# A change to a kernel

A Trainium2 kernel in raw Bass. Each change is traced through the code before it is run; then its result is given, and at the end why.

## The inputs

From the reference program:

~~~python
kernel_name = 'mk_gnn_resnorm_d2_gnn_r8_10e588'
~~~

The reference program's inputs, by name, type and shape:

~~~text
x: float32 [2500, 256]
src: int32 [82500]
dst: int32 [82500]
edge_type_8: int32 [82500]
edge_weight1: float32 [82500, 1]
L0_gnn_basis: float32 [2, 8, 256, 256]
L0_gnn_coeff: float32 [2, 8, 8]
L0_gnn_bias: float32 [2, 256]
L1_gnn_W_in: float32 [256, 256]
L1_gnn_b_in: float32 [256]
L1_gnn_W_agg: float32 [3, 256, 256]
L1_gnn_W_self: float32 [3, 256, 256]
L1_gnn_b_hid: float32 [3, 256]
L1_gnn_W_out: float32 [256, 256]
L1_gnn_b_out: float32 [256]
~~~

## The kernel

This version passes the check below. Parts that the changes do not touch are left out, as marked.

~~~python
from contextlib import ExitStack
import concourse.bass as bass
from concourse import mybir
F32 = mybir.dt.float32
BF16 = mybir.dt.bfloat16
F32R = mybir.dt.float32r
U8 = mybir.dt.uint8
F16 = mybir.dt.float16
I32 = mybir.dt.int32
ALU = mybir.AluOpType
ACT = mybir.ActivationFunctionType
AX = mybir.AxisListType.X
N = 2500
D = 256
E = 82500
R = 8
T = 645
# ... lines 18 to 21 left out
TW = SW * TA
# ... lines 23 to 25 left out
NS = 8 * NB
JB = 20
PB = 125
CH = 500
# ... lines 30 to 39 stand in the diff
NSS = 8
AHEAD = 6
NR = 8
EARLY = 3
# ... lines 44 to 46 left out
WPE = 2
NP = 4
NV = 6
EPS = 1e-5
NCH = 123
# ... lines 52 to 56 left out
def apply_plan():
    plan = ({}, {})
    for l in range(2):
        for g in range(NW):
            end = min(TW * g + TW, T) - 1
            if l == 1 and g == NW - 1:
                continue
            first, by = (41, 1) if l == 0 and g == 0 else (end + 4, 2) if g < NW - 2 else (end + 3, 1)
            for k in range(10 if l == 0 else 14 if g < NW - 2 else 11):
                tile = end + 2 + (k + 1) // 2 if l == 0 and g == NW - 2 else first + by * k
# ... lines 67 to 76 left out
def chores_by(t):
    return min(NCH, sum(1 + (u % 3 == 0) if u < 40 else 1 - u % 2 for u in range(t + 1 - LAG)))
def row_plan(spans):
    plan = {}
    for j, (begin, tile) in enumerate(spans):
# ... lines 82 to 88 left out
SP_ROWS = row_plan([(SP_TILES[j - 1] - ROW_LEAD if j else 2, tile) for j, tile in enumerate(SP_TILES)])
ACT_ROWS = [row_plan(spans) for spans in ACT_SPANS]
POOLED = [n for n in range(2 * T) if n not in BY_ROWS]
PLACE = {n: p for p, n in enumerate(POOLED)}
# ... lines 93 to 101 left out
def unit_plan():
    plan = {}
    for gi in range(LASTG):
        first, by = (92 + 60 * gi, 6) if gi < 8 else (572, 3) if gi == 8 else (602, 2)
        for u in range(2 * NC):
            plan.setdefault(first + by * u, []).append((gi, u // 2, u % 2))
# ... lines 108 to 113 left out
OWN = {tile: u for u, tile in enumerate(OWN_TILES)}
LAST_CV = [(c, i) for i in range(3) for c in range(3)] + [(c, i) for c in (3, 4) for i in range(3)]
EARLY_CV = {634 + i: 95 + i for i in range(6)}
def block_of(gi, c, i):
    if gi < 9:
        return 10 * gi + 2 * c + i
    return 90 + c if gi < LASTG else 95 + LAST_CV.index((c, i))
# ... lines 121 to 123 left out
UNIT_TILE = {unit_of(gi_, c_, mo_): t_ for t_, us in UNITS.items() for gi_, c_, mo_ in us}
BLOCKS_AT = {}
for t_, us in UNITS.items():
# ... lines 127 to 132 stand in the diff
def program(nc, x, ramp, ramp_col, src_rows, srcT, dstT, etT, wT, large, small, basis, coeff, bias, W_in, b_in, W_agg, W_self,
            b_rows, W_out, b_out, out):
    def dram(name, shape, dt=F32):
        return nc.dram_tensor(name, shape, dt, kind="Internal").ap()
    H1 = dram("H1", (N + 1, D))
    X1 = dram("X1", (N, D))
    Ad = dram("Ad", (N + 16, NS), U8)
    T1, T2 = dram("T1", (N, R * D)), dram("T2", (N, R * D))
    H = [dram(f"H{i}_", (N, D)) for i in range(4)]
    Adb = Ad.rearrange("(o n) f -> o (n f)", o=1)
    with ExitStack() as ctx:
        def sb(n, s, d):
            return ctx.enter_context(nc.sbuf_tensor(n, s, d))
        def sem(name):
            return ctx.enter_context(nc.semaphore(name))
        size = {F32: 4, I32: 4, BF16: 2, F16: 2, U8: 1}
        def lay(reg, *items):
            off, got = 0, []
            for shape, dt in items:
                n = 1
                for s in shape:
                    n *= s
                nb = (n * size[dt] + 31) // 32 * 32
                assert off + nb <= reg.shape[1] * 4, (shape, off + nb)
                v = reg[:, off // 4:(off + nb) // 4]
                v = (v if dt == F32 else v.bitcast(dt))[:, 0:n]
                if len(shape) == 2:
                    v = v.rearrange("p (a b) -> p a b", b=shape[1])
                elif len(shape) == 3:
                    v = v.rearrange("p (a b c) -> p a b c", b=shape[1], c=shape[2])
                got.append(v)
                off += nb
            return got
# ... lines 166 to 168 left out
        iot = sb("iot", [128, 128], F32)
        iotN = sb("iotN", [128, NB], F16)
        ip = sb("ip", [128, 1], F32)
# ... lines 172 to 182 left out
        di = sb("di", [128, T], I32)
        si = sb("si", [128, T], I32)
        ei = sb("ei", [128, T], I32)
        ba = sb("ba", [128, NW], F32)
        bai = sb("bai", [128, NW], I32)
        pd1 = sb("pd1", [128, NW], F32)
        ba2 = sb("ba2", [128, NA], F32)
        ba2i = sb("ba2i", [128, NA], I32)
        pd2 = sb("pd2", [128, NA], F32)
        off = sb("off", [128, NA], I32)
        chk = sb("chk", [128, 16], F32)
# ... lines 194 to 199 stand in the diff
        GS = ei[:, 0:512].bitcast(F32).rearrange("p (s f) -> p s f", f=256)
        GS8 = ei[:, 0:512].bitcast(U8).rearrange("p (s f) -> p s f", f=4 * D)
        GA = di[:, 0:512].bitcast(F32).rearrange("p (s f) -> p s f", f=256)
        GA8 = di[:, 0:512].bitcast(U8).rearrange("p (s f) -> p s f", f=4 * D)
        row_at = ei[0:len(SP_TILES) + len(ACT_TILES), 512:640]
        mask = sb("mask", [128, NW], F32)
        df, sf, aq, offf, rowf = lay(hT[:, :, :].rearrange("p k n -> p (k n)"), *[((T,), F32)] * 3, ((NA,), F32), ((NB,), F32))
        with ExitStack() as inner:
            RX = inner.enter_context(nc.sbuf_tensor("RX", [128, 13808], F32))
# ... lines 209 to 214 stand in the diff
            ((NSS, 128), F32), ((2, 2048), F32), ((2, 16 * ZC), F32), ((2, 128), F32), ((2, 256), F32),
            ((2, 256), F32), ((2, 256), F32), ((2, 256), F32), ((2, 256), F32), ((2, 256), F32), ((N + 12,), U8))
        ZA = ZA.rearrange("p s (q c) -> p s q c", c=ZC)
        Dr = Nr.rearrange("p a b -> p (a b)")[:, 0:5 * CH].rearrange("p (s n) -> p s n", n=CH)
        diag = [v[:, k, h * 128:(h + 1) * 128] for v in (xw, xT) for k in range(2) for h in range(2)]
        with ExitStack() as inner:
            sagg = inner.enter_context(nc.sbuf_tensor("sagg", [128, 2, N], F32))
            D8 = inner.enter_context(nc.sbuf_tensor("D8", [128, 2, N + 12], U8))
# ... lines 223 to 228 stand in the diff
        sb("pad", [128, 1308], F32)
        Ah = [AhG[0:PB, h, :, :] for h in range(HALVES)] + [AhS[0:PB, h, :, :] for h in range(2 * NC - HALVES)]
        Ar = sb("Ar", [128, NR, CH], F32R)
# ... lines 232 to 236 left out
        bank = [ctx.enter_context(nc.psum_tensor(f"bank{i}", [128, 512], F32)) for i in range(8)]
        s_src0, s_src, s_dst, s_et, s_wgt, s_base, s_bas0, s_bas1, s_wts = (
            sem("s_" + n) for n in ("src0", "src", "dst", "et", "wgt", "base", "bas0", "bas1", "wts"))
# ... lines 240 to 242 left out
        s_ix, s_at = sem("s_ix"), sem("s_at")
        s_row, s_rowA = [sem("s_row0"), sem("s_row1")], [sem("s_rowA0"), sem("s_rowA1")]
        s_sel, s_sum = sem("s_sel"), sem("s_sum")
# ... lines 246 to 252 left out
        s_chore, s_diag, s_w1p, s_w1c = (sem("s_" + n) for n in ("chore", "diag", "w1p", "w1c"))
        s_hot, s_cnt, s_aw8, s_ad = (sem("s_" + n) for n in ("hot", "cnt", "aw8", "ad"))
# ... lines 255 to 258 left out
        s_part, s_acc, s_half, s_own, s_ownd, s_owns, s_fin = (
            sem("s_" + n) for n in ("part", "acc", "half", "own", "ownd", "owns", "fin"))
        s_ah = [sem(f"s_ah{h}") for h in range(2 * NC)]
        s_node, s_hi, s_lo = sem("s_node"), sem("s_hi"), sem("s_lo")
        s_arP, s_arA, s_arD, s_agg, s_mean, s_relu = (sem("s_" + n) for n in ("arP", "arA", "arD", "agg", "mean", "relu"))
        s_x1b = [sem(f"s_x1b{i}") for i in range(4)]
        s_bias, s_out, s_y = sem("s_bias"), sem("s_outp"), sem("s_y")
        s_o, s_po, s_od = sem("s_o"), sem("s_po"), [sem(f"s_od{i}") for i in range(4)]
# ... lines 267 to 272 stand in the diff
            e.dma_start(wgt[:, :], wT).then_inc(s_wgt, 16)
            e.wait_ge(s_bas0, 32)
            for i, w in enumerate([W_in, W_agg[0], W_self[0], W_agg[1], W_self[1], W_agg[2], W_self[2], W_out]):
                e.dma_start(wts[:, i, :, :], w.rearrange("(k p) o -> p k o", p=128)).then_inc(s_wts, 16)
            for t_, s_ in ((b1, bias[0:1, :]), (b2, bias[1:2, :]), (bo, b_out)):
                e.dma_start(t_[:, :], s_.to_broadcast([128, 256])).then_inc(s_wts, 16)
            e.dma_start(bT[:, :], b_in).then_inc(s_wts, 16)
        def act_setup(e):
            e.dma_start(si[:, 0:FIRST], srcT[:, 0:FIRST]).then_inc(s_src0, 16)
            e.dma_start(si[:, FIRST:T], srcT[:, FIRST:T]).then_inc(s_src, 16)
            e.dma_start(ba2i[:, :], small.to_broadcast([128, NA])).then_inc(s_base, 16)
            e.dma_start(bai[:, :], large.to_broadcast([128, NW])).then_inc(s_base, 16)
            e.dma_start(ip[:, :], ramp_col).then_inc(s_iota, 16)
            e.dma_start(rowf, ramp.to_broadcast([128, NB])).then_inc(s_iota, 16)
            e.dma_start(cf[:, :], coeff.to_broadcast([128, 128])).then_inc(s_bas0, 16)
            e.dma_start(bas0, basis[0].rearrange("b (k p) o -> p b k o", p=128)).then_inc(s_bas0, 16)
            e.dma_start(bas1, basis[1].rearrange("b (k p) o -> p b k o", p=128)).then_inc(s_bas1, 16)
        def rows_of(e, n, table, index):
            t, slot = n % T, PLACE[n] % NG
            k = edge_rows(t)
            e.indirect_dma_start(G[0:k, slot, :], None, table, bass.IndirectOffsetOnAxis(ap=index[0:k, t:t + 1], axis=0)).then_inc(
# ... lines 294 to 298 left out
        def dve_setup(e):
# ... lines 300 to 306 left out
            e.tensor_scalar(ba[:, :], ba[:, :], float(N - 128), None, ALU.min).then_inc(s_prep, 1)
            e.tensor_scalar(pd2[:, 0:1], ba2[:, NA - 1:NA], -1.0, float(N), ALU.mult, ALU.add).then_inc(s_prep, 1)
            e.wait_ge(s_prep, 4)
            e.memset(ba[:, 0:1], 0.0).then_inc(s_prep, 1)
            e.memset(ba[:, NW - 1:NW], float(N - 128)).then_inc(s_prep, 1)
# ... lines 312 to 314 left out
            e.tensor_tensor(offf[:, 0:nf].rearrange("p (w t) -> p w t", t=SW), ba2[:, 0:nf].rearrange("p (w t) -> p w t", t=SW),
                            ba[:, 0:NW - 1].unsqueeze(2).to_broadcast([128, NW - 1, SW]), ALU.subtract).then_inc(s_prep, 1)
            e.tensor_scalar(offf[:, nf:NA], ba2[:, nf:NA], ba[:, NW - 1:NW], None, ALU.subtract).then_inc(s_prep, 1)
            e.tensor_tensor(pd1[:, 1:NW], ba[:, 1:NW], ba[:, 0:NW - 1], ALU.subtract).then_inc(s_prep, 1)
            e.tensor_tensor(pd2[:, 1:NA], ba2[:, 1:NA], ba2[:, 0:NA - 1], ALU.subtract).then_inc(s_prep, 1)
# ... lines 320 to 322 left out
            e.tensor_tensor(c1[:, :].rearrange("p (w t) -> p w t", t=TA), df.rearrange("p (w t) -> p w t", t=TA),
                            ba2[:, :].unsqueeze(2).to_broadcast([128, NA, TA]), ALU.subtract).then_inc(s_prep, 1)
            e.tensor_tensor(aq[:, 0:T - 1], df[:, 1:T], df[:, 0:T - 1], ALU.subtract).then_inc(s_prep, 1)
            e.wait_ge(s_iota, 32)
            e.tensor_scalar(idn[:, :], rowf[:, 0:128], ip[:, 0:1], None, ALU.is_equal).then_inc(s_idn, 1)
# ... lines 328 to 337 left out
            for n, (_, v) in enumerate(low):
                e.tensor_scalar(chk[:, n:n + 1], chk[:, n:n + 1], -1.0, float(v), ALU.mult, ALU.add).then_inc(s_prep, 1)
            for n, (_, v) in enumerate(high):
                e.tensor_scalar(chk[:, 5 + n:6 + n], chk[:, 5 + n:6 + n], float(-v), None, ALU.add).then_inc(s_prep, 1)
# ... lines 342 to 344 left out
            e.scalar_tensor_tensor(c2[:, :], ei[:, :], 16.0, c1[:, :], ALU.mult, ALU.add).then_inc(s_prep, 1)
# ... lines 346 to 355 left out
        def dve_bases(e):
            e.tensor_copy(bai[:, :], ba[:, :]).then_inc(s_prep, 1)
            e.tensor_copy(off[:, :], offf).then_inc(s_prep, 1)
            e.tensor_scalar(ba2i[:, :], ba2[:, :], float(NS), None, ALU.mult).then_inc(s_prep, 1)
            e.tensor_scalar(pd1[:, 1:NW], pd1[:, 1:NW], -1.0, ip[:, 0:1], ALU.mult, ALU.add).then_inc(s_prep, 1)
            e.tensor_scalar(pd2[:, 1:NA], pd2[:, 1:NA], -8.0, None, ALU.mult).then_inc(s_prep, 1)
# ... lines 362 to 365 left out
        def pool_fast(e):
            e.wait_ge(s_src, 16)
            for p in range(FIRST, len(POOLED)):
                n = POOLED[p]
                e.wait_ge(s_sum, POOLED[p - NG] + 1)
# ... lines 371 to 389 left out
        def dve_weight(e, i):
            if i < 48 or i >= 59:
# ... lines 392 to 396 left out
                part = bank[5 if q else 1][:, :].rearrange("p (k o) -> p k o", o=256)
# ... lines 398 to 426 left out
        def dve_counts(e, a):
            for u in range(0 if a == 0 else a + 2, min(T, a + 3)):
# ... lines 429 to 436 left out
                e.tensor_scalar(Nr[:, u % NSL, :], iotN[:, :], bcol[:, u:u + 1], None, ALU.is_equal).then_inc(s_hot, 1)
# ... lines 438 to 446 left out
        def dve_own(e, u):
# ... lines 448 to 452 left out
            e.scalar_tensor_tensor(b, b, bT[:, 2 + mo:3 + mo], dg, ALU.add, ALU.mult).then_inc(s_ownd, 1)
            e.wait_ge(s_acc, own_acc(u))
            e.wait_ge(s_ownd, u + 1)
            e.tensor_tensor(o, b, o, ALU.add).then_inc(s_owns, 1)
        def dve_low(e, g):
# ... lines 458 to 460 left out
            e.scalar_tensor_tensor(hsP[:, g % NP, 1, :], post_bank(g)[:, 0:256], mask[:, g:g + 1], hsP[:, g % NP, 0, :].bitcast(F32),
                                   ALU.mult, ALU.subtract).then_inc(s_lo0, 1)
        def dve_unit(e, gi, c, mo):
# ... lines 464 to 467 left out
            else:
# ... lines 469 to 471 left out
                e.tensor_tensor(o, unit_bank(q)[:, 0:CH], o, ALU.add).then_inc(s_acc, 1)
        def dve_final(e, u):
# ... lines 474 to 479 left out
            e.tensor_tensor(agT[:, c % 2, mo, :], final_bank(u)[:, 0:CH], sagg[:, mo, c * CH:(c + 1) * CH], ALU.add).then_inc(s_fin, 1)
        def dve_post(e, l, g, k):
            s, gg = g % 2, l * NW + g
            if l == 0 and k == 9:
# ... lines 484 to 488 left out
                e.tensor_tensor(hw[:, s, :], Pg[:, s, :], b1[:, :], ALU.add).then_inc(s_hw, 1)
            if l == 1 and k == 9:
# ... lines 491 to 495 left out
                e.tensor_tensor(hw[:, s, :], Pg[:, s, :], b2[:, :], ALU.add).then_inc(s_hw, 1)
                e.wait_ge(s_xw[s], 16 * (g // 2 + 1))
                e.wait_ge(s_hw, gg + 1)
                e.tensor_tensor(hw[:, s, :], hw[:, s, :], xw[:, s, :], ALU.add).then_inc(s_res, 1)
# ... lines 500 to 503 left out
            if l == 1 and k == 10:
                e.wait_ge(s_std, g + 1)
                e.reciprocal(sm[:, s, 3:4], sm[:, s, 2:3]).then_inc(s_rec, 1)
                if g < 2:
                    e.wait_ge(s_h1, 16 * NW)
                    e.wait_ge(s_sum, T + FIX)
# ... lines 510 to 513 left out
                e.tensor_scalar(h1w[:, s, :], hw[:, s, :], sm[:, s, 0:1], sm[:, s, 3:4], ALU.subtract, ALU.mult).then_inc(s_x1, 1)
            if l == 1 and k == 13:
                dve_low(e, g)
        def dve_carry1(e, l, g):
# ... lines 518 to 520 left out
            e.tensor_scalar(Ew[:, s, :], iot[:, :], pd1[:, g:g + 1], None, ALU.is_equal).then_inc(s_carry1, 1)
        def dve_add(e, l, w):
# ... lines 523 to 530 left out
            e.wait_ge(s_sum, l * T + min(T, TA * w + TA))
            e.tensor_tensor(o, o, bank[2 + wg % 3][:, 0:256].rearrange("p (q c) -> p q c", c=16), ALU.add).then_inc(s_za, 1)
        def dve_select(e, v):
            u = v % T
            if v >= NSS:
                e.wait_ge(s_sum, v - NSS + 1)
# ... lines 537 to 543 stand in the diff
            e.wait_ge(s_fixi, 1)
            e.scalar_tensor_tensor(idxf, sf[:, 0:FIX], float(-N), lowm, ALU.add, ALU.mult).then_inc(s_fixi, 1)
            e.wait_ge(s_fixi, 3)
            e.tensor_scalar(siF, idxf, float(N), None, ALU.add).then_inc(s_fixi, 1)
        def dve_layer(e, l):
            for t in range(T + (TAIL if l == 0 else 2)):
                n = l * T + t
                for u in range((0 if l == 0 else AHEAD) if t == 0 else t + AHEAD - 1, min(T, t + AHEAD)):
                    dve_select(e, l * T + u)
# ... lines 553 to 558 stand in the diff
                    for u in range(AHEAD):
                        dve_select(e, T + u)
                    for u in range(FIX):
                        e.wait_ge(s_fixi, 4)
                        e.tensor_scalar(P[:, u, :], iot[:, :], srcB[:, u:u + 1], None, ALU.is_equal).then_inc(s_fixh, 1)
# ... lines 564 to 588 left out
        def act_diag(e, m_):
# ... lines 590 to 592 left out
            if m_ >= 8:
                e.wait_ge(s_w1p, m_ - 7)
            e.activation(diag[m_ % 8], idn[:, :], ACT.Copy, scale=cf[:, m_:m_ + 1]).then_inc(s_diag, 1)
        def act_weight(e, n):
            for m_ in range(0 if n == 0 else n + 6, min(8 * WPE, n + 7)):
                act_diag(e, m_)
            r, b = divmod(n, 8)
            if b == 7:
                e.wait_ge(s_w1p, n + 1)
                e.copy(W1[:, :, r * 256:(r + 1) * 256], bank[6 + r % 2][:, :].rearrange("p (k o) -> p k o", o=256)).then_inc(s_w1c, 1)
        def act_clear(e, l, g, k):
# ... lines 604 to 607 left out
            e.copy(o, zero[:, 0:1].to_broadcast([128, 4 * ZC])).then_inc(s_clear, 1)
        count_at = []
        def act_counts(e, a):
# ... lines 611 to 622 left out
            e.copy(Aw8[:, w % 4, :], bank[6 + w % 2][:, 0:NB]).then_inc(s_aw8, 1)
# ... lines 624 to 638 left out
        def act_block(e, n):
# ... lines 640 to 649 left out
            e.copy(ArP[:, n % NV, :], A8[:, g % NP, c * CH:(c + 1) * CH]).then_inc(s_cv, 1)
        def act_degree(e, b):
# ... lines 652 to 657 left out
            e.copy(Dr[0:PB, b % 5, :], Dg[q % 3][0:PB, b % 5 * CH:(b % 5 + 1) * CH]).then_inc(s_dcv, 1)
        def post_bank(g):
            return bank[1 if g < NW - 1 else 0]
        def act_post(e, l, g, k):
            s, gg = g % 2, l * NW + g
            if k == 7:
# ... lines 664 to 666 left out
                e.copy(Pg[:, s, :], bank[0][:, 0:256]).then_inc(s_pg, 1)
# ... lines 668 to 677 left out
            if l == 1 and k == 11:
# ... lines 679 to 681 left out
                e.copy(xT[:, s, :], post_bank(g)[:, 0:256]).then_inc(s_xT, 1)
            if l == 1 and k == 12:
# ... lines 684 to 689 left out
                if g == 0:
                    e.wait_ge(s_chore, NCH)
                e.wait_ge(s_hwin, g + 1)
                e.copy(hT[:, :, bass.ds(r, 128)], hwn[:, s, :].rearrange("p (k n) -> p k n", n=128)).then_inc(s_put, 1)
# ... lines 694 to 700 left out
        def act_fix(e, w):
            e.wait_ge(s_fixm, w + 1)
            if w > 1:
                e.wait_ge(s_sum, T + TA * (w - 1))
            e.copy(Cs[:, w % 2, :], bank[1 if w % 2 else 5][:, 0:128]).then_inc(s_fixc, 1)
        def act_layer(e, l):
            for t in range(T + (TAIL if l == 0 else 2)):
# ... lines 708 to 723 left out
                if l == 0 and LAG <= t < 8 * WPE + LAG:
# ... lines 725 to 728 left out
                if l == 1:
                    for b in BLOCKS_AT.get(t, []):
                        act_block(e, b)
                    if t in EARLY_CV:
# ... lines 733 to 738 stand in the diff
            e.wait_ge(s_diag, n + 1)
            e.matmul(bank[6 + r % 2][:, :], diag[n % 8], bas0[:, b, :, :].rearrange("p k o -> p (k o)"), start=(b == 0),
                     stop=(b == 7)).then_inc(s_w1p, 1)
# ... lines 742 to 754 left out
        def pe_apply(e, l, g, k):
            W = (W1, W2)[l]
            s, gg = g % 2, l * NW + g
            if k == 0:
                e.wait_ge(s_za, l * NA + min(NA, SW * (g + 1)))
                if l == 0 and g == 0:
                    e.wait_ge(s_chore, 48)
                    e.wait_ge(s_w1c, WPE)
                if l == 1 and g == 0:
                    e.wait_ge(s_chore, NCH)
                if gg > 0:
                    e.wait_ge(s_pg, gg)
            for q in range(2 * k, 2 * k + 2):
                c, r = divmod(q, 8)
                mm = e.matmul(bank[0][:, 0:256], ZA[:, s, q, 0:128], W[:, c, r * 256:(r + 1) * 256], start=(q == 0),
                              stop=(g == 0 and q == 15))
            if k == 7:
                if g > 0:
                    e.wait_ge(s_carry1, l * (NW - 1) + g)
                    mm = e.matmul(bank[0][:, 0:256], Ew[:, s, :], Pg[:, 1 - s, :], start=False, stop=True)
                mm.then_inc(s_prod, 1)
        def pe_post(e, g, k):
            s, tb = g % 2, post_bank(g)
            if k == 11:
# ... lines 779 to 783 left out
                for c in range(2):
                    mm = e.transpose(tb[:, c * 128:(c + 1) * 128], h1w[:, s, c * 128:(c + 1) * 128], idn[:, :])
                mm.then_inc(s_x1t, 1)
            if k == 12:
                e.wait_ge(s_xT, g + 1)
                for mo in range(2):
                    for c in range(2):
                        mm = e.matmul(tb[:, 256 + 128 * mo:384 + 128 * mo], wts[:, 0, c, mo * 128:(mo + 1) * 128],
                                      xT[:, s, c * 128:(c + 1) * 128], start=(c == 0), stop=(c == 1))
                mm.then_inc(s_win, 1)
            if k == 13:
                e.wait_ge(s_hwin, g + 1)
                for c in range(2):
                    mm = e.matmul(tb[:, 0:256], hwn[:, s, c * 128:(c + 1) * 128], wts[:, 1, c, :], start=(c == 0), stop=(c == 1))
                mm.then_inc(s_node0, 1)
        def pe_unit(e, gi, c, mo):
# ... lines 800 to 811 left out
            for i, g in enumerate(ws):
                n = block_of(gi, c, i)
                e.wait_ge(s_cv, n + 1)
                for part in range(2):
                    mm = e.matmul(unit_bank(q)[:, 0:CH], hsP[:, g % NP, part, mo * 128:(mo + 1) * 128], ArP[:, n % NV, :],
                                  start=(i + part == 0), stop=(i == len(ws) - 1 and part == 1))
            mm.then_inc(s_part, 1)
        def pe_own(e, u):
# ... lines 820 to 827 left out
            for k in range(2):
                mm = e.matmul(own_bank(u)[:, 0:CH], wts[:, 2, k, mo * 128:(mo + 1) * 128], hT[:, k, c * CH:(c + 1) * CH],
                              start=(k == 0), stop=(k == 1))
            mm.then_inc(s_own, 1)
        def pe_columns(e, c):
            e.wait_ge(s_dmax, c + 1)
            for j in range(4 * c, 4 * c + 4):
                mm = e.matmul(bank[6 + c % 2][0:PB, j - 4 * c:j - 4 * c + 1], degb[0:1, j * PB:(j + 1) * PB], onef[0:1, 0:1], start=True, stop=True)
            mm.then_inc(s_dcol, 1)
        def pe_half(e, i, u):
# ... lines 838 to 847 left out
            for part in range(2):
                mm = e.matmul(final_bank(u)[:, 0:CH], hsP[:, g % NP, part, mo * 128:(mo + 1) * 128], ArP[:, n % NV, :],
                              start=(i + part == 0), stop=False)
            mm.then_inc(s_half, 1)
        def pe_final(e, u):
# ... lines 853 to 857 left out
            for i in range(0 if u >= HALVES else 2, 3):
                g, n = GROUPS[LASTG][i], block_of(LASTG, c, i)
                e.wait_ge(s_cv, n + 1)
                for part in range(2):
                    mm = e.matmul(final_bank(u)[:, 0:CH], hsP[:, g % NP, part, mo * 128:(mo + 1) * 128], ArP[:, n % NV, :],
                                  start=(i + part == 0), stop=(i + part == 3))
            mm.then_inc(s_part, 1)
# ... lines 865 to 873 left out
        def pe_sums_of(e, l, t):
# ... lines 875 to 886 left out
            for c in range(2):
                if ahead:
                    e.matmul(bank[2 + wg % 3][:, c * 128:(c + 1) * 128], h1w[:, (NW - 1) % 2, c * 128:(c + 1) * 128], Cs[:, w % 2, :],
                             start=True, stop=False)
                for i in range(TA):
                    n, k = l * T + t - TA + 1 + i, edge_rows(t - TA + 1 + i)
                    if n in PLACE:
# ... lines 894 to 899 stand in the diff
                        if c == 0:
                            e.wait_ge(s_row[q % 2], 16 * 128 * (q // 2 + 1))
                    else:
                        q = ACT_TILES.index(n - l * T, ACT_FIRST[l])
                        rows = GA[:, q % 2, c * 128:(c + 1) * 128]
                        if c == 0:
                            e.wait_ge(s_rowA[q % 2], 16 * 128 * (q // 2 + 1))
                    mm = e.matmul(bank[2 + wg % 3][:, c * 128:(c + 1) * 128], rows,
                                  S[0:k, n % NSS, :], start=(i == 0 and not ahead), stop=(i == TA - 1))
                    if c == 1:
                        mm.then_inc(s_sum, 1)
        def pe_fix(e, w):
            if w == 0:
                e.wait_ge(s_chore, NCH)
# ... lines 914 to 917 left out
            for i in range(TA):
                u = TA * w + i
                mm = e.matmul(bank[1 if w % 2 else 5][:, 0:128], P[:, u, :], S[:, (T + u) % NSS, :], start=(i == 0),
                              stop=(i == TA - 1))
            mm.then_inc(s_fixm, 1)
        def pe_layer(e, l):
            for t in range(T + (TAIL if l == 0 else 2)):
# ... lines 925 to 932 left out
                for g, k in STEPS[l].get(t, []):
                    if k < 8:
                        pe_apply(e, l, g, k)
                    elif l == 1:
# ... lines 937 to 942 stand in the diff
                if l == 1:
                    for gi, c, mo in UNITS.get(t, []):
                        pe_unit(e, gi, c, mo)
# ... lines 946 to 961 left out
        def sp_load_x(e, g):
# ... lines 963 to 965 left out
            else:
                e.wait_ge(s_w1p, 8 * WPE)
            e.dma_start(xw[:, g % 2, :], x[bass.ds(r, 128), :]).then_inc(s_xw[g % 2], 16)
        def sp_zero_rows(e):
            e.wait_ge(s_zero, 2)
            e.dma_start(H1[LOW:N, :], h1w[:, 0, :]).then_inc(s_zrow, 16)
# ... lines 972 to 978 stand in the diff
            _, values = nc.values_load_multi_w_load_instructions(
                ei[row:row + 1, 512 + r:512 + r + ROW_AT], engines=[engine], min_val=0, max_val=(N - 1) * 4 * D,
                skip_runtime_bounds_check_because="indices are numbers of rows of the table")
            return values
        sp_at, act_at = [], []
        def sp_rows(e, l, t):
            table, many = bytes_of(x if l == 0 else H1), len(SP_TILES)
            for j, r in SP_ROWS.get(t, []):
# ... lines 987 to 991 left out
                if r == 0 and q > 1:
                    e.wait_ge(s_sum, (q - 2) // many * T + SP_TILES[(q - 2) % many] + 1)
                if r % ROW_AT == 0:
                    sp_at[:] = row_addresses(j, r, mybir.EngineType.SP)
                e.dma_start(GS8[r:r + 1, q % 2, :], table[0:1, bass.ds(sp_at[r % ROW_AT], 4 * D)]).then_inc(s_row[q % 2], 16)
        def act_rows(e, l, t):
            table = bytes_of(x if l == 0 else H1)
            for j, r in ACT_ROWS[l].get(t, []):
# ... lines 1000 to 1004 left out
                if r == 0 and q > 1:
                    e.wait_ge(s_sum, (T if q - 2 >= ACT_FIRST[1] else 0) + ACT_TILES[q - 2] + 1)
                if r % ROW_AT == 0:
                    act_at[:] = row_addresses(len(SP_TILES) + q, r, mybir.EngineType.Activation)
                e.dma_start(GA8[r:r + 1, q % 2, :], table[0:1, bass.ds(act_at[r % ROW_AT], 4 * D)]).then_inc(s_rowA[q % 2], 16)
        def sp_layer(e, l):
            if l == 0:
                sp_indices(e)
# ... lines 1013 to 1018 stand in the diff
                        e.wait_ge(s_h1w, g + 1)
                        sp_store(e, H1, g, h1w[:, g % 2, :], s_h1)
                    if l == 1 and k == 10:
# ... lines 1022 to 1030 left out
        def sp_load_rows(e, g):
            r = row_base(e, bai[0:1, g:g + 1], N - 128)
            if g == 0:
                e.wait_ge(s_prod, NW)
                e.wait_ge(s_chore, NCH)
                e.wait_ge(s_w1p, 8 * WPE)
# ... lines 1037 to 1041 left out
        def sp_load_degrees(e, q):
            c, first = q // 4, q % 4 * 5
# ... lines 1044 to 1047 left out
            e.dma_start(Dg[q % 3][0:PB, 0:N].rearrange("p (j n) -> p j n", n=CH),
                        Ad[first * PB:(first + 5) * PB, c * CH:(c + 1) * CH].rearrange("(j p) n -> p j n", p=PB)).then_inc(s_d8[q % 3], 16)
        def sp_load_half(e, h):
            c, first = h // 2, h % 2 * (JB // 2)
            e.dma_start(Ah[h], Ad[first * PB:(first + JB // 2) * PB, c * CH:(c + 1) * CH].rearrange("(j p) n -> p j n", p=PB)).then_inc(
# ... lines 1053 to 1066 left out
        def convert(e, n, on_act):
# ... lines 1068 to 1076 left out
            if on_act:
                e.copy(o, i_).then_inc(s_arA, 1)
# ... lines 1079 to 1089 left out
        def pe_node(e, l, j):
# ... lines 1091 to 1096 left out
            for k in range(2):
                mm = e.matmul(b[0:PB, 0:256], hT[:, k, j * PB:(j + 1) * PB], wts[:, 1 + 2 * l, k, :], start=(k == 0), stop=(k == 1))
            mm.then_inc(s_node, 1)
# ... lines 1100 to 1107 left out
        def dve_node(e, l, j):
            e.wait_ge(s_hi, (l - 1) * JB + j + 1)
            e.scalar_tensor_tensor(hs[0:PB, j, 1, :], bank[6 + j % 2][0:PB, 0:256], rdc[0:PB, j:j + 1], hs[0:PB, j, 0, :].bitcast(F32),
                                   ALU.mult, ALU.subtract).then_inc(s_lo, 1)
        def pe_aggregate(e, l, c, j):
# ... lines 1113 to 1126 left out
            for mo in range(2):
                for q in range(2):
                    mm = e.matmul(bank[bs[mo]][:, 0:CH], hs[0:PB, j, q, mo * 128:(mo + 1) * 128], Ar[0:PB, n % NR, :],
# ... lines 1130 to 1179 left out
        def pe_output(e, j):
# ... lines 1181 to 1187 left out
            for k in range(2):
                mm = e.matmul(out_bank(j)[0:PB, 0:256], hT[:, k, j * PB:(j + 1) * PB], wts[:, 7, k, :], start=(k == 0), stop=(k == 1))
# ... lines 1190 to 1241 left out
        def pe_mean_layers(e):
# ... lines 1243 to 1267 left out
            for l in (1, 2):
                for c in range(NC):
                    for j in range(JB):
# ... lines 1271 to 1274 left out
                        begun, _ = out_at(l, c, j)
# ... lines 1276 to 1280 left out
        def act_mean_layers(e):
# ... lines 1282 to 1310 left out
            for l in (1, 2):
                for c in range(NC):
                    for j in range(JB):
# ... lines 1314 to 1319 left out
                        begun, _ = out_at(l, c, j)
# ... lines 1321 to 1426 left out
        def pe_turned(e, src_):
            for k in range(2):
                mm = e.transpose(bank[2][:, k * 128:k * 128 + PB], src_[0:PB, k * 128:(k + 1) * 128], idn[0:PB, 0:PB])
# ... lines 1430 to 1433 left out
        def pe_product(e, pairs, cols, done):
            last = 2 * len(pairs) - 1
            for i, (h_, w_) in enumerate(pairs):
                for k in range(2):
                    mm = e.matmul(bank[3][0:PB, 0:cols], h_[:, k, 0:PB], w_[:, k, :], start=(i + k == 0), stop=(2 * i + k == last))
# ... lines 1439 to 1582 left out
        def sp_general(e):
            take(e, k_start)
            sp_put(e, brow, b_rows.to_broadcast([128, 4 * D]), k_back)
            with e.Fori(0, JB) as k:
                take(e, k_z)
                e.dma_start(vz[0:PB, :], block(x, k)).then_inc(k_x, 16)
# ... lines 1589 to 1606 left out
            with e.Fori(0, JB) as k:
                take(e, k_z)
                e.dma_start(vz[0:PB, :], block(H[3], k)).then_inc(k_x, 16)
# ... lines 1610 to 1613 left out
        block_ = ctx.enter_context(nc.Block())
# ... lines 1615 to 1618 left out
        def _(e):
# ... lines 1620 to 1627 left out
        def _(e):
# ... lines 1629 to 1636 left out
        def _(e):
# ... lines 1638 to 1646 left out
        def _(e):
# ... lines 1648 to 1651 left out
                pool_general(e)
        @block_.sync
        def _(e):
            sp_setup(e)
# ... lines 1656 to 1661 stand in the diff
                sp_mean_layers(e)
            with e.Else():
                sp_general(e)
def kernel(x, src, dst, edge_type_8, edge_weight1, L0_gnn_basis, L0_gnn_coeff, L0_gnn_bias, L1_gnn_W_in, L1_gnn_b_in,
           L1_gnn_W_agg, L1_gnn_W_self, L1_gnn_b_hid, L1_gnn_W_out, L1_gnn_b_out):
    import numpy as np
# ... lines 1668 to 1670 left out
    def tiles(a, pad):
        a = np.asarray(a).reshape(-1)
        a = np.concatenate([a, np.full(T * 128 - E, pad, a.dtype)])
        return np.ascontiguousarray(a.reshape(T, 128).T)
    dst = np.asarray(dst)
    arrays = {
# ... lines 1677 to 1683 stand in the diff
        "wT": tiles(edge_weight1, 0.0),
        "large": np.ascontiguousarray(dst[::TW * 128].reshape(1, NW)),
        "small": np.ascontiguousarray(dst[::TA * 128].reshape(1, NA)),
        "basis": np.asarray(L0_gnn_basis),
        "coeff": np.asarray(L0_gnn_coeff).reshape(1, 128),
        "bias": np.asarray(L0_gnn_bias),
        "W_in": np.asarray(L1_gnn_W_in),
        "b_cols": np.ascontiguousarray(np.concatenate([np.asarray(L1_gnn_b_in).reshape(2, 128),
                                                       np.asarray(L1_gnn_b_hid).reshape(6, 128)]).T),
        "b_rows": np.concatenate([np.asarray(L1_gnn_b_in).reshape(1, D), np.asarray(L1_gnn_b_hid)]).reshape(1, 4 * D),
        "W_agg": np.asarray(L1_gnn_W_agg),
        "W_self": np.asarray(L1_gnn_W_self),
        "W_out": np.asarray(L1_gnn_W_out),
        "b_out": np.asarray(L1_gnn_b_out).reshape(1, D),
    }
    arrays = {k: np.ascontiguousarray(v) for k, v in arrays.items()}
    nc = bacc.Bacc("TRN2", target_bir_lowering=False, num_devices=1)
    h = {k: nc.dram_tensor("in_" + k, v.shape, mb.dt.from_np(v.dtype), kind="ExternalInput").ap() for k, v in arrays.items()}
    o = nc.dram_tensor("out", (N, D), mb.dt.float32, kind="ExternalOutput").ap()
    program(nc, h["x"], h["ramp"], h["ramp_col"], h["src_rows"], h["srcT"], h["dstT"], h["etT"], h["wT"], h["large"], h["small"], h["basis"], h["coeff"], h["bias"],
# ... lines 1704 to 1706 left out
~~~

## The check

Each version is built for the chip and then run in the instruction-level simulator with its race detector on. The run must end, and the outputs must be finite and agree with the reference within bounds. A version can fail by a data race, a semaphore race, a deadlock, NaN or inf, wrong values, a read of memory that it has not written, or a refusal by the build. The simulator fills memory that was never written with NaN and refuses most reads of bytes that still belong to an earlier tile. The race detector takes semaphore waits and drains, with what follows from them, as order. Queue order serves between TensorE's matmuls and transposes, except in the row-tile case below; on another engine it does not order a compute instruction's write after an earlier compute instruction's read, whatever the distance. It also counts as data races, when nothing orders them, two engines on one PSUM bank and 32-partition quadrant, reads included; two matmuls from different row tiles of one tiling mode into one bank and quadrant; and two Pool instructions in which different Q7 cores both read or both write the same 16 partitions, the cores being counted from each operand's start partition. A wait on an engine's compute instruction covers its earlier compute instructions. Most reads of SBUF or PSUM bytes last written under another tensor's name are refused, padding included.

## Change 1, to the kernel above

~~~diff
--- before.py
+++ after.py
@@ -30,10 +30,11 @@
 NC = 5
 NG = 16
 SP_TILES = [64 + 51 * j for j in range(12)]
-ACT_SPANS = ([(16, 102)] + [(90 + 82 * j, 184 + 82 * j) for j in range(6)], [(24, 150), (138, 262), (410, 500), (488, 585)])
+ACT_SPANS = ([(16, 102), (90, 184), (196, 360), (360, 540)], [(24, 150), (138, 262), (410, 500), (488, 585)])
 ACT_TILES = [tile for spans in ACT_SPANS for _, tile in spans]
 ACT_FIRST = (0, len(ACT_SPANS[0]))
-BY_ROWS = {l * T + tile for l in range(2) for tile in SP_TILES + [tile for _, tile in ACT_SPANS[l]]}
+HOT_TILES = [215 + 32 * j for j in range(12)]
+BY_ROWS = set(HOT_TILES) | {l * T + tile for l in range(2) for tile in SP_TILES + [tile for _, tile in ACT_SPANS[l]]}
 ROW_LEAD = 12
 ROW_AT = 16
 NSL = 8
@@ -127,6 +128,15 @@
     for gi_, c_, mo_ in us:
         if mo_ == 0:
             BLOCKS_AT.setdefault(t_ - 4, []).extend(block_of(gi_, c_, i_) for i_ in range(len(GROUPS[gi_])))
+HOT_LOAD = {tile - 27: j for j, tile in enumerate(HOT_TILES)}
+HOT_MAKE = {tile - 13: j for j, tile in enumerate(HOT_TILES)}
+HOT_SUM = {tile - 9 + i: (j, i) for j, tile in enumerate(HOT_TILES) for i in range(4)}
+HOT_COPY = {tile - 4: j for j, tile in enumerate(HOT_TILES)}
+X_PARTS = ((0, 6), (6, 12), (12, 17), (17, 20))
+X_HOMES = ((0, 12), (12, 17), (17, 20))
+X_LOAD = 185
+X_HIGH = {189 + i: i for i in range(4)}
+X_LOW = {192 + 2 * i: i for i in range(4)}
 def take(e, sem, v=1):
     e.wait_ge(sem, v)
     e.sem_clear(sem)
@@ -194,6 +204,8 @@
         flag = sb("flag", [128, 1], I32)
         st = sb("st", [128, 4, 6], F32)
         sm = sb("sm", [128, 4, 4], F32)
+        with ExitStack() as inner:
+            hot = inner.enter_context(nc.sbuf_tensor("hot", [128, JB, 128], F32R))
         degb = sb("degb", [128, N], F32)
         rdc = sb("rdc", [128, JB], F32)
         hT = sb("hT", [128, 2, N], F32)
@@ -209,6 +221,11 @@
             RY = inner.enter_context(nc.sbuf_tensor("RY", [128, 20480], F32))
         bas0, bas1, W1 = lay(RX, ((8, 2, 256), F32), ((8, 2, 256), F32), ((2, 2048), F32))
         bas = [bas0, bas1]
+        x_raw = [lay(RX, ((JB, D), F32), ((12, D), F32))[1], lay(RX, ((48, D), F32), ((5, D), F32))[1],
+                 RY[:, 17984:17984 + 3 * D].rearrange("p (j f) -> p j f", f=D)]
+        _, _, hot_at, hot_src, hot_ramp, GH = lay(
+            hT[:, :, :].rearrange("p k n -> p (k n)"), ((T,), F32), ((T,), F32), ((2, 128), I32), ((128,), F32), ((JB,), F32),
+            ((2, D), F32))
         P, Cs, lowm, srcB, idxf, siF = lay(RX, ((FIX, 128), F32), ((2, 128), F32), *[((FIX,), F32)] * 3, ((FIX,), I32))
         (Mr, Nr, Aw8, Mp, G, S, W2, ZA, Ew, Pg, hw, h1w, xw, xT, hwn, D8c) = lay(
             RY, ((NSL, 128), BF16), ((NSL, NB), BF16), ((4, NB), U8), ((4, 128), BF16), ((NG, 256), F32),
@@ -223,6 +240,14 @@
             A8 = inner.enter_context(nc.sbuf_tensor("A8", [128, NP, N + 4], U8))
             ArP = inner.enter_context(nc.sbuf_tensor("ArP", [128, NV, CH], F32R))
             hsP = inner.enter_context(nc.sbuf_tensor("hsP", [128, NP, 2, 256], F32R))
+        with ExitStack() as inner:
+            xh = inner.enter_context(nc.sbuf_tensor("xh", [128, JB, D], F32R))
+            xl0 = inner.enter_context(nc.sbuf_tensor("xl0", [128, 12, D], F32R))
+            inner.enter_context(nc.sbuf_tensor("kept_W1", [128, 4096], F32))
+            xl1 = inner.enter_context(nc.sbuf_tensor("xl1", [128, 5, D], F32R))
+            inner.enter_context(nc.sbuf_tensor("kept_RY", [128, 18224], F32))
+            xl2 = inner.enter_context(nc.sbuf_tensor("xl2", [128, 3, D], F32R))
+        x_low = [xl0, xl1, xl2]
         Dg = [D8[:, 0, :], D8[:, 1, :], D8c]
         AhS = sb("AhS", [128, NC * 2 - HALVES, JB // 2, CH], U8)
         AhG = sb("AhG", [128, HALVES, JB // 2, CH], U8)
@@ -267,6 +292,7 @@
         (k_start, k_own, k_ix, k_rows, k_prod, k_z, k_x, k_tr, k_ht, k_mm, k_cp, k_row, k_st, k_back, k_y, k_bn, k_sq, k_gather, k_xd, k_md) = (
             sem("k_" + n) for n in ("start", "own", "ix", "rows", "prod", "z", "x", "tr", "ht", "mm", "cp", "row", "st", "back",
                                     "y", "bn", "sq", "gather", "xd", "md"))
+        s_xin, s_xhi, s_xlo, s_hat, s_hsrc, s_hone, s_hsum, s_hrow = k_own, k_ix, k_rows, k_prod, k_z, k_x, k_tr, k_ht
         def sp_setup(e):
             e.dma_start(di[:, :], dstT).then_inc(s_dst, 16)
             e.dma_start(ei[:, :], etT).then_inc(s_et, 16)
@@ -537,7 +563,58 @@
             if v == 0:
                 e.wait_ge(s_wgt, 16)
             e.tensor_scalar(S[:, v % NSS, :], iot[:, :], c2[:, u:u + 1], wgt[:, u:u + 1], ALU.is_equal, ALU.mult).then_inc(s_sel, 1)
+        def x_part(homes, a, b):
+            k = [h for h, (first, end) in enumerate(X_HOMES) if first <= a and b <= end][0]
+            return homes[k][0:PB, a - X_HOMES[k][0]:b - X_HOMES[k][0], :]
+        def sp_nodes(e):
+            e.wait_ge(s_chore, NCH)
+            e.wait_ge(s_w1p, 8 * WPE)
+            for a, b in X_HOMES:
+                e.dma_start(x_part(x_raw, a, b), x[a * PB:b * PB, :].rearrange("(j p) f -> p j f", p=PB)).then_inc(s_xin, 16)
+        def act_high(e, i):
+            a, b = X_PARTS[i]
+            e.wait_ge(s_xin, 16 * len(X_HOMES))
+            e.copy(xh[0:PB, a:b, :], x_part(x_raw, a, b)).then_inc(s_xhi, 1)
+        def dve_low_x(e, i):
+            a, b = X_PARTS[i]
+            e.wait_ge(s_xhi, i + 1)
+            e.tensor_tensor(x_part(x_low, a, b), x_part(x_raw, a, b), xh[0:PB, a:b, :].bitcast(F32), ALU.subtract).then_inc(s_xlo, 1)
+        def sp_hot(e, q):
+            if q > 1:
+                e.wait_ge(s_hsrc, q - 1)
+            k = len(SP_TILES) + len(ACT_TILES) + q
+            e.dma_start(hot_at[0:PB, q % 2, :], src_rows[k:k + 1, :].to_broadcast([PB, 128])).then_inc(s_hat, 16)
+        def dve_hot(e, q):
+            if q == 0:
+                e.tensor_scalar(hot_ramp, iot[:, 0:JB], float(PB), ip[:, 0:1], ALU.mult, ALU.add).then_inc(s_hone, 1)
+            e.wait_ge(s_hat, 16 * (q + 1))
+            e.wait_ge(s_hone, q + 1)
+            e.tensor_copy(hot_src[0:PB, :], hot_at[0:PB, q % 2, :]).then_inc(s_hsrc, 1)
+            if q > 0:
+                e.wait_ge(s_hsum, q)
+            e.wait_ge(s_hsrc, q + 1)
+            e.tensor_tensor(hot[0:PB, :, :], hot_src[0:PB, :].unsqueeze(1).to_broadcast([PB, JB, 128]),
+                            hot_ramp[0:PB, :].unsqueeze(2).to_broadcast([PB, JB, 128]), ALU.is_equal).then_inc(s_hone, 1)
+        def pe_hot(e, q, i):
+            if i == 0:
+                if q == 0:
+                    e.wait_ge(s_xlo, len(X_PARTS))
+                else:
+                    e.wait_ge(s_hrow, q)
+                e.wait_ge(s_hone, q + 2)
+            for j in range(5 * i, 5 * i + 5):
+                for part in range(2):
+                    side = xh[0:PB, j, :] if part == 0 else x_part(x_low, j, j + 1)[:, 0, :]
+                    mm = e.matmul(bank[5][:, 0:D], hot[0:PB, j, :], side, start=(j + part == 0), stop=(j == JB - 1 and part == 1))
+            if i == 3:
+                mm.then_inc(s_hsum, 1)
+        def act_hot(e, q):
+            if q > 1:
+                e.wait_ge(s_sum, HOT_TILES[q - 2] + 1)
+            e.wait_ge(s_hsum, q + 1)
+            e.copy(GH[:, q % 2, :], bank[5][:, 0:D]).then_inc(s_hrow, 1)
         def dve_fix_indices(e):
+            e.wait_ge(s_hsum, len(HOT_TILES))
             e.wait_ge(s_chore, NCH)
             e.tensor_scalar(lowm, sf[:, 0:FIX], float(LOW), None, ALU.is_lt).then_inc(s_fixi, 1)
             e.tensor_scalar(srcB, sf[:, 0:FIX], float(-LOW), None, ALU.add).then_inc(s_fixi, 1)
@@ -553,6 +630,10 @@
                 if l == 0 and t == 8:
                     e.wait_ge(s_ix, 16)
                     e.tensor_scalar(row_at, row_at, 4 * D, None, ALU.mult).then_inc(s_at, 1)
+                if l == 0 and t in X_LOW:
+                    dve_low_x(e, X_LOW[t])
+                if l == 0 and t in HOT_MAKE:
+                    dve_hot(e, HOT_MAKE[t])
                 if l == 0 and t == 600:
                     dve_fix_indices(e)
                 if l == 0 and t == T + 2:
@@ -733,6 +814,10 @@
                         act_block(e, EARLY_CV[t])
                     for b in D_BLOCK.get(t + 2, []):
                         act_degree(e, b)
+                if l == 0 and t in X_HIGH:
+                    act_high(e, X_HIGH[t])
+                if l == 0 and t in HOT_COPY:
+                    act_hot(e, HOT_COPY[t])
                 act_rows(e, l, t)
         def pe_weight(e, n):
             r, b = divmod(n, 8)
@@ -894,6 +979,11 @@
                         rows = G[0:k, PLACE[n] % NG, c * 128:(c + 1) * 128]
                         if c == 0:
                             e.wait_ge(s_land[PLACE[n] % NG], 16 * (PLACE[n] // NG + 1))
+                    elif n in HOT_TILES:
+                        q = HOT_TILES.index(n)
+                        rows = GH[:, q % 2, c * 128:(c + 1) * 128]
+                        if c == 0:
+                            e.wait_ge(s_hrow, q + 1)
                     elif n - l * T in SP_TILES:
                         q = l * len(SP_TILES) + SP_TILES.index(n - l * T)
                         rows = GS[:, q % 2, c * 128:(c + 1) * 128]
@@ -937,6 +1027,8 @@
                         pe_post(e, g, k)
                 if l == 0 and LAG <= t < 8 * WPE + LAG:
                     pe_weight(e, t - LAG)
+                if l == 0 and t in HOT_SUM:
+                    pe_hot(e, *HOT_SUM[t])
                 if t < T:
                     for a in COUNTS.get(n, []):
                         pe_counts(e, a)
@@ -972,7 +1064,7 @@
             e.dma_start(H1[N:N + 1, :], h1w[0:1, 0, :]).then_inc(s_zrow, 16)
             e.wait_ge(s_zrow, 32)
         def sp_indices(e):
-            e.dma_start(row_at, src_rows).then_inc(s_ix, 16)
+            e.dma_start(row_at, src_rows[0:len(SP_TILES) + len(ACT_TILES), :]).then_inc(s_ix, 16)
         def bytes_of(table):
             return table.bitcast(U8).rearrange("(o n) f -> o (n f)", o=1)
         def row_addresses(row, r, engine):
@@ -1013,6 +1105,10 @@
                 sp_zero_rows(e)
             for t in range(T + (TAIL if l == 0 else 2)):
                 n = l * T + t
+                if l == 0 and t == X_LOAD:
+                    sp_nodes(e)
+                if l == 0 and t in HOT_LOAD:
+                    sp_hot(e, HOT_LOAD[t])
                 sp_rows(e, l, t)
                 for g, k in STEPS[l].get(t, []):
                     if l == 0 and k == 9:
@@ -1656,6 +1752,7 @@
             with e.If(fits(e)):
                 e.wait_ge(s_prep, 40)
                 sp_layer(e, 0)
+                e.wait_ge(s_hsum, len(HOT_TILES))
                 for g in range(2):
                     sp_load_x(e, g)
                 sp_layer(e, 1)
@@ -1677,7 +1774,7 @@
         "x": np.asarray(x),
         "ramp": np.arange(NB, dtype=np.float32).reshape(1, NB),
         "ramp_col": np.arange(128, dtype=np.float32).reshape(128, 1),
-        "src_rows": np.ascontiguousarray(np.stack([np.asarray(src).reshape(-1)[128 * t:128 * (t + 1)] for t in SP_TILES + ACT_TILES])),
+        "src_rows": np.ascontiguousarray(np.stack([np.asarray(src).reshape(-1)[128 * t:128 * (t + 1)] for t in SP_TILES + ACT_TILES + HOT_TILES])),
         "srcT": tiles(src, 0),
         "dstT": tiles(dst, N - 1),
         "etT": tiles(edge_type_8, 0),
~~~

### Trace

1. Inventory, in the diff's order.
 - Constants: layer 0 `ACT_SPANS` falls from 7 to 4; twelve `HOT_TILES` (215, 247, ..., 567) enter `BY_ROWS`.
 - Schedules: `HOT_*`, `X_*`.
 - SBUF: `hot` over `degb`; `x_raw`, `hot_at`, `hot_src`, `hot_ramp`, `GH` as views; `xh`, `xl0`, `xl1`, `xl2` over RX/RY.
 - Semaphores: eight `k_` names reused.
 - New functions on SP, ACT, DVE and PE; bank 5 used in layer 0.
 - A wait in `dve_fix_indices`; a new branch in `pe_sums_of`; `src_rows` sliced on the device and lengthened on the host; a wait before `sp_load_x`.

2. Tile sets. SP_TILES are 64, 115, 166, 217, 268, 319, 370, 421, 472, 523, 574, 625. ACT tiles of layer 0 are 102, 184, 360, 540. None equals a hot tile, so each n has one source. `n in HOT_TILES` compares n = l*T + t, so layer 1 keeps its gathers. `PLACE` and `POOLED` derive from `BY_ROWS` and agree.

3. ACT rows. `ACT_FIRST` becomes (0, 4). Slot q%2 and target `16*128*(q//2+1)` follow q. For q=3 (begins at 360) the reuse wait is on tile 184; for q=4 (layer 1, begins at 24) on tile 360 of layer 0. `row_at` has 12+8 = 20 rows, and the slice of `src_rows` has 20. Hot row k = 20+q falls within 32 rows.

4. Addresses over RX and RY, in floats. `bas0` and `bas1` are 0..8192, W1 8192..12288. `x_raw[0]` is 5120..8192, `x_raw[1]` 12288..13568 (limit 13808), `x_raw[2]` RY 17984..18752. The second stack gives xh 0..5120, xl0 5120..8192, W1 kept, xl1 12288..13568, then 18224 kept, xl2 31792..32560. 31792-13808 = 17984, so xl2 lies exactly on `x_raw[2]`. The low part overwrites its own raw input in place, element for element, while ACT writes xh, which no raw block touches.

5. Who else holds those bytes? The bases: `sp_nodes` waits for `s_chore` NCH and `s_w1p` 16. With NB=320 and ZC=144 (left-out constants, fitting RY's 20480) RY 17984 is the start of `xw`, and 768 floats reach half of `xT`. In layer 0 those hold `diag`, read last by the 16th `s_w1p` matmul. `sp_load_x` now sits behind `e.wait_ge(s_hsum, len(HOT_TILES))`. `P`, `Cs` and `lowm` are first written after the new wait on `s_hsum` 12 in `dve_fix_indices`. They are written before being read under RX.

6. High and low parts. `s_xin` is awaited at 48, all three DMAs in full. ACT gives `s_xhi` 1..4, DVE part i waits i+1, and PE waits `s_xlo` 4. Rows 0..6, 6..12, 12..17, 17..20 each lie in one home. Both parts are F32R like the one-hot, so the matmul operands match in dtype, and high plus low keeps the precision of the value.

7. `hot` is 20*128*4 = 10240 bytes. `degb` (10000) plus `rdc` (80) come to about 10080 to 10112, so hot runs 128 to 160 bytes into `hT`, onto the first columns of `df`. Is `df` read after DVE step 202? The printed reads are in `dve_setup` (c1, aq); `c1` and `c2` serve later. The lines of `dve_counts` that might read it are left out; what is printed there uses `bcol`. Nothing printed reads df late. `degb` and `rdc` belong to the degree work of layer 1.

8. Views in hT: df 0..648, sf 648..1296, hot_at 1296..1552, hot_src ..1680, hot_ramp ..1704, GH ..2216. sf is untouched, as `dve_fix_indices` needs. The rest covers aq, offf and part of rowf, all prep data. Is `hot_ramp`, written before the wait on `s_hat`, ordered after DVE's reads of aq? `dve_low_x` at 192 waited through ACT on SP, which had waited for `s_prep` 40 and the chores. GH by ACT follows `s_hsum`, which follows `s_hone` from DVE. Closed.

9. `dve_hot`, q=0: ramp brings `s_hone` to 1, wait 1 passes, copy gives `s_hsrc` 1, compare gives `s_hone` 2; PE waits 2. q=1: wait 2, copy, wait `s_hsum` 1, compare gives 3. q=11: waits 12, `s_hsum` 11, gives 13. The copy overwrites `hot_src` only after the previous compare. `hot_ramp` = 125j + p matches row j*125+p.

10. `pe_hot`: four calls of 5 blocks, start only at j=0 part 0, stop at j=19 part 1, all in bank 5, with PE calls at tile-9 to tile-6. q>0 waits for `s_hrow` q, so ACT has read the bank. Chore users of bank 5 on DVE are covered by `s_hone`. `pe_fix` writes bank 5 after PE waited for `s_hrow` 12 at tile 567. Other matmuls between the calls go to other banks, so no `first_mm` of theirs clears bank 5's bits; the Trainium skill (PSUM page) makes that clear per bank and quadrant.

11. `GH` slot: `act_hot` q>1 waits for `s_sum` of tile q-2, whose increment is on the c==1 matmul. PE waits for `s_hrow` q+1 at c==0. Times: make 202, sum 206..209, copy 211, use 215; each wait looks back, so no cycle. The last chore is at u=176; with `t - LAG` it ends near SP's step 185 for the left-out LAG, ahead of ACT 189 and DVE 192 if LAG is below 13.

12. Can two `s_hat` DMAs meet one wait? The Trainium skill's DMA page warns that two DMAs in flight on one semaphore can fill each other's count. Load q issues at SP 188+32q and waits only for `s_hsrc` q-1, that is, copy q-2. DVE waits for load q at 202+32q. So load q+1 is not held by its own lines until wait q has passed. Other SP waits in between: stores at k=9 wait for `s_h1w`, which follows DVE of that tile. With windows of 24 tiles these fall at 24g+45: 213 lies between 202 and 220, 237 between 234 and 252, but 261 and 285 miss 266..284. Only left-out lines (987 to 991, 1022 to 1030), where stores of the counts may wait on `s_aw8`, could order load 3 after wait 2. This is not shown, and stays open.

13. `hot_at` data itself is safe: slot q%2 is rewritten only after copy q-2.

14. Weighing. Layout, values, bank 5 and slots all close. The riskiest new access is the shared `s_hat` count, held for q=0 and q=1 by `s_h1w`, and later only if SP's left-out waits come often enough. A fault there would be reported as a semaphore race. The second risk is a late read of `df`. A pass is the more likely forecast.

Verdict before the run: it passes the check (chance of passing: 69 in 100).

### Result

The version failed with a semaphore race.

~~~text
SemaphoreRace: SP (I-40770) increments semaphore 235:k_prod from 16 to 32 and is not ordered after DVE (I-20629)'s wait for it >= 16, which can be met by SP (I-40507) (incremented it to 16) and also by this update: on hardware the wait may pass after either.
~~~

## Trying a fix

Step 12 found this fault: `s_hat` is `k_prod`, the increment from 16 to 32 is SP's `sp_hot` load 1, and the wait for 16 is DVE's `dve_hot` 0. The `s_h1w` hold it assumed there does not order them. Load q must follow copy q-1.

~~~diff
--- before.py
+++ after.py
@@ -581,6 +581,6 @@
             e.tensor_tensor(x_part(x_low, a, b), x_part(x_raw, a, b), xh[0:PB, a:b, :].bitcast(F32), ALU.subtract).then_inc(s_xlo, 1)
         def sp_hot(e, q):
-            if q > 1:
-                e.wait_ge(s_hsrc, q - 1)
+            if q > 0:
+                e.wait_ge(s_hsrc, q)
             k = len(SP_TILES) + len(ACT_TILES) + q
             e.dma_start(hot_at[0:PB, q % 2, :], src_rows[k:k + 1, :].to_broadcast([PB, 128])).then_inc(s_hat, 16)
~~~

Load q now follows copy q-1, which follows DVE's wait for 16*q, so each later increment of `s_hat` is ordered after every earlier wait; slot reuse stays covered. SP at step 188+32q looks back to DVE step 170+32q, so a cycle is unlikely. The remaining risk is a fault hidden so far, such as a late read of `df` under `hot` in a left-out line. Chance of passing: 82 in 100.

The patched version passed the check.

The pass confirms that the guard on copy q-1 closes the reported order: load q now follows DVE's wait for load q-1. The patched version was not run on a chip. The patch cures the fault with two changed lines. It gives up the overlap of two index loads, since load q cannot be issued before copy q-1, and the second half of `hot_at` no longer buys a load ahead. The sentence "Load q must follow copy q-1" is stricter than the rule: one semaphore per slot, as for `s_row`, would also answer it, and with the first guard `s_hsrc` q-1 it would keep that load ahead. The other shared count, `s_xin`, is awaited at its full 48 and needs no mending.

## Why change 1 failed

For a wait for at least a count of DMA increments, such as DVE's for `s_hat`, an increment that the wait did not count is safe only when it is ordered after the wait or after the increments that the wait counted. Issue from the same queue does not order two DMAs' increments. The second way would need SP to wait for load q-1's full count before it issues load q, and the printed `sp_hot` has no such wait. The Trainium skill's DMA page gives the hazard behind this.

Before the change these loads did not exist. The alternating row loads kept one semaphore per slot, `s_row[q % 2]` and `s_rowA[q % 2]`, and `s_ix` served a single DMA.

A chip could be harmed. By the page, an SP DMA over 125 partitions uses 5 engines, and the sequencer posts 11 at once. Two such loads in flight give 22, which passes the wait of 16 before load 0 has landed, and DVE would copy stale indices. The 32-step gap makes that unlikely, but nothing forbids it (not run).

The trace in hindsight. Step 12 found the right semaphore and rule, then excused the very pair reported: "With windows of 24 tiles these fall at 24g+45: 213 lies between 202 and 220". The 24 was assumed.

The printed code gives 30. `block_of` has two windows in each of groups 0 to 8, one in group 9 and three in the last, so 22 windows. `first, by = (92 + 60 * gi, 6)` spends 60 tiles on two windows, and 22 windows of 30 just cover T = 645. Around these loads step k=9 then falls at 30g+51, which is 201 and 231. The wait at 201 covers DVE work before step 202 only. The row wait for tile 268 asks for `s_sum` of tile 166, which does not cover DVE's wait either.

Step 14 repeated the error as "held for q=0 and q=1", and leaned on possible unseen waits for the rest. The late read of `df` feared in step 7 concerns a layout that the patched version keeps; it passed the simulator.

To carry over. When two buffered DMAs share one counting semaphore, check that each next load is issued behind the consumer's wait for the previous one, or behind the issuer's own wait for the previous load's full count; otherwise give each slot its own semaphore. A reuse guard on load q-2 protects the slot but not the count, and a wait credited with the order needs its step worked out from the printed schedule.
